# A change to a kernel

A Trainium2 kernel in raw Bass. Each change is traced through the code before it is run; then its result is given, and at the end why.

## The inputs

From the reference program:

~~~python
kernel_name = 'mk_sandwich_d1_jaxref_r8_17b569'
_drawn_inputs = setup_inputs
def setup_inputs(seed: int=0):
    np.random.seed(seed)
    _w = jnp.asarray
    def _L0_attn_setup():
        import jax, jax.numpy as jnp
        import numpy as np
        K_FACTOR = 0.5
        key = jax.random.key(seed)
        k1, k2, k3, k4 = jax.random.split(key, 4)
        B, S, H, I = (1, 256, 512, 1376)
        x = jax.random.normal(k1, (B, S, H), dtype=jnp.float32)
        w_gate = jax.random.normal(k2, (I, H), dtype=jnp.float32) * 0.02
        w_up = jax.random.normal(k3, (I, H), dtype=jnp.float32) * 0.02
        w_down = jax.random.normal(k4, (H, I), dtype=jnp.float32) * 0.02
        return {'x': x, 'w_gate': w_gate, 'w_up': w_up, 'w_down': w_down}
    _L0_attn_in = _L0_attn_setup()
    def _L0_ffn_setup():
        import jax, jax.numpy as jnp
        import numpy as np
        BLOCK = 128
        def weight_dequant(w, scale, block=BLOCK):
            O, I = w.shape
            wb = w.reshape(O // block, block, I // block, block)
            return (wb * scale[:, None, :, None]).reshape(O, I)
        key = jax.random.key(seed)
        k1, k2, k3 = jax.random.split(key, 3)
        B, S, D_IN, D_OUT = (4, 256, 512, 512)
        x = jax.random.normal(k1, (B, S, D_IN), dtype=jnp.float32)
        weight = jax.random.normal(k2, (D_OUT, D_IN), dtype=jnp.float32)
        weight_scale = jax.random.uniform(k3, (D_OUT // BLOCK, D_IN // BLOCK), dtype=jnp.float32, minval=0.5, maxval=1.5)
        return {'x': x, 'weight': weight, 'weight_scale': weight_scale}
    _L0_ffn_in = _L0_ffn_setup()
    _d = {'L0_attn_x': _L0_attn_in['x'], 'L0_attn_w_gate': _L0_attn_in['w_gate'], 'L0_attn_w_up': _L0_attn_in['w_up'], 'L0_attn_w_down': _L0_attn_in['w_down'], 'L0_ffn_weight': _L0_ffn_in['weight'], 'L0_ffn_weight_scale': _L0_ffn_in['weight_scale']}
    _x0 = _d['L0_attn_x']
    _d['L0_attn_x'] = jax.random.normal(jax.random.fold_in(jax.random.key(seed), 1), (1, 2048, 512), dtype=_x0.dtype)
    del _x0
    return _d
def setup_inputs(seed=0):
    import zlib
    import numpy as np
    out = dict(_drawn_inputs(seed))
    spreads = {}
    factors = {}
    for name, (base, spread) in spreads.items():
        noise = np.random.default_rng([zlib.crc32(name.encode()), seed]).standard_normal(out[name].shape)
        drawn = base * np.exp(spread * noise) if base else spread * noise
        out[name] = jnp.asarray(drawn.astype(out[name].dtype))
    for name, factor in factors.items():
        out[name] = (out[name] * factor).astype(out[name].dtype)
    return out
~~~

## The kernel

This version passes the check below. Parts that the changes do not touch are left out, as marked.

~~~python
from contextlib import ExitStack
import concourse.bass as bass
from concourse import mybir
ALU = mybir.AluOpType
ACT = mybir.ActivationFunctionType
F32 = mybir.dt.float32
F32R = mybir.dt.float32r
BF16 = mybir.dt.bfloat16
I32 = mybir.dt.int32
I8 = mybir.dt.int8
P = 128
BANK = 512
EPS = 1e-5
MEDIAN_PER_MEAN = 0.8145
SPACING_PER_MEAN = 1.2666e-3
GAINS = (1.0, 0.8, 0.5, 0.4, 0.25, 0.3)
COUNTS = len(GAINS) + 1
WINDOW = 8
def sandwich_kernel(nc: bass.Bass, x: bass.AP, w_gate_t: bass.AP, w_up_t: bass.AP, w_down_t: bass.AP,
                    w_lin_t: bass.AP, lin_scale_t: bass.AP, out: bass.AP):
    TOKENS, H = x.shape
    INNER = w_gate_t.shape[1]
    TILES = TOKENS // P
    KC = H // P
    DROP = INNER // 2
    BLOCKS = -(-INNER // P)
    LAST = INNER - (BLOCKS - 1) * P
    BANKS = [(b, min(BANK, INNER - b)) for b in range(0, INNER, BANK)]
    GROUPS = [(b, min(4, BLOCKS - b)) for b in range(0, BLOCKS, 4)]
    NG = len(GROUPS)
    DOWN_LOAD = 2
    PADS = WINDOW - 1
# ... lines 33 to 36 left out
    with ExitStack() as ctx:
        def sb(name, shape, dt):
            return ctx.enter_context(nc.sbuf_tensor(name, shape, dt))
        def ps(name, width):
            return ctx.enter_context(nc.psum_tensor(name, [P, width], F32))
        def sem(name):
            return ctx.enter_context(nc.semaphore(name))
# ... lines 44 to 47 left out
        def raw_and_low(name, shape):
            words = shape[1] * shape[2]
            raw = weights_low[:, taken[0]:taken[0] + words].rearrange("p (c n) -> p c n", c=shape[1])
            low = nc.alloc_sbuf_tensor_at(name + "_lo", shape, F32R, offset=low_at + 4 * taken[0])
            taken[0] += words
            return raw, low
# ... lines 54 to 56 left out
        lin_raw, lin_lo = raw_and_low("lin", [P, KC, H])
# ... lines 58 to 60 left out
        lin_hi = sb("lin_hi", [P, KC, H], F32R)
        lin_scale = sb("lin_scale", [P, KC * KC], F32)
        x_in = sb("x_in", [P, 2, H], F32)
        x_res = sb("x_res", [P, 2, H], F32)
# ... lines 65 to 72 left out
        normed = sb("normed", [P, H], F32)
        x2_hat = sb("x2_hat", [P, H], F32)
        x2T_hi = sb("x2T_hi", [P, H], F32R)
        x2T_lo = sb("x2T_lo", [P, H], F32R)
# ... lines 77 to 104 left out
            def __init__(self, name):
                self.parts = sb(name + "_parts", [P, 6], F32)
                self.mean_var = sb(name + "_mean_var", [P, 2], F32)
                self.var_eps = sb(name + "_var_eps", [P, 1], F32)
                self.rstd = sb(name + "_rstd", [P, 1], F32)
                self.taken = sem(name + "_stats_taken")
                self.ready = sem(name + "_rstd_ready")
        ln_in, ln_mlp, ln_mid, ln_lin = (Stats("ln_" + n) for n in ("in", "mlp", "mid", "lin"))
        ps_gate = ps("ps_gate", 3 * BANK)
        ps_up = ps("ps_up", 3 * BANK)
        ps_lin = ps("ps_lin", BANK)
        ps_down = ps("ps_down", BANK)
        FLAG = 3 * BANK - 2
# ... lines 118 to 128 left out
        lin_scaled, lin_hi_ready, lin_lo_ready = sem("lin_scaled"), sem("lin_hi_ready"), sem("lin_lo_ready")
# ... lines 130 to 136 left out
        product_ready, masked_ready = sem("product_ready"), sem("masked_ready")
        mT_done, mT_hi_ready, mT_lo_ready = sem("mT_done"), sem("mT_hi_ready"), sem("mT_lo_ready")
        down_done, down_read = sem("down_done"), sem("down_read")
        x2_hat_ready = sem("x2_hat_ready")
        x2T_done, x2T_hi_ready, x2T_lo_ready = sem("x2T_done"), sem("x2T_hi_ready"), sem("x2T_lo_ready")
        lin_done, lin_read, out_ready = sem("lin_done"), sem("lin_read"), sem("out_ready")
        def each_iteration(eng, iteration):
            def known(i):
                iteration(i, i % 2, lambda d: 0 <= i + d < TILES)
            for i in range(4):
                known(i)
            with eng.Fori(2, TILES // 2 - 1) as pair:
                for b in range(2):
                    iteration(pair * 2 + b, b, lambda d: True)
            for i in range(TILES - 2, TILES + 2):
                known(i)
        EARLY_DOWN = COUNTS - 1
        def wait(eng, semaphore, value):
            if not isinstance(value, int) or value > 0:
                eng.wait_ge(semaphore, value)
        block = ctx.enter_context(nc.Block())
        @block.sync
        def _(sp):
            def load_x_in(n, b):
                sp.dma_start(x_in[:, b, :], x_tiles[n]).then_inc(x_in_loaded[b], 16)
            def load_x_res(n, b):
                sp.dma_start(x_res[:, b, :], x_tiles[n]).then_inc(x_res_loaded[b], 16)
            load_x_in(0, 0)
            for c in range(KC):
                sp.dma_start(gate_raw[:, c, :], w_gate_t[c * P:(c + 1) * P, :]).then_inc(gate_loaded[c], 16)
            load_x_in(1, 1)
            for c in range(KC):
                sp.dma_start(up_raw[:, c, :], w_up_t[c * P:(c + 1) * P, :]).then_inc(up_loaded[c], 16)
            full = (BLOCKS - 1) * P
            for n, c0 in enumerate(range(0, BLOCKS - 1, DOWN_LOAD)):
                c1 = min(c0 + DOWN_LOAD, BLOCKS - 1)
                sp.dma_start(down_raw[:, c0:c1, :],
                             w_down_t[c0 * P:c1 * P, :].rearrange("(c p) h -> p c h", p=P)
                             ).then_inc(down_loaded[n], 16)
            sp.dma_start(down_raw[0:LAST, BLOCKS - 1, :], w_down_t[full:INNER, :]).then_inc(down_loaded[-1], 16)
            load_x_res(0, 0)
            load_x_res(1, 1)
            sp.dma_start(lin_scale[:, :], lin_scale_t.rearrange("(o n) -> o n", o=1).to_broadcast([P, KC * KC])
                         ).then_inc(lin_loaded, 16)
            sp.dma_start(lin_raw[:, :, :], w_lin_t.rearrange("(c p) h -> p c h", p=P)).then_inc(lin_loaded, 16)
            def iteration(i, b, has):
                if has(2):
                    sp.wait_ge(xT_done, i + 1)
                    load_x_in(i + 2, b)
                if has(-2):
                    sp.wait_ge(out_ready, i - 1)
                    sp.dma_start(out_tiles[i - 2], x_res[:, b, :]).then_inc(out_stored[b], 16)
                    if has(0):
                        sp.wait_ge(out_stored[b], (i - b) * 8)
                        load_x_res(i, b)
            each_iteration(sp, iteration)
            for b in range(2):
                sp.wait_ge(out_stored[b], 16 * (TILES // 2))
        @block.gpsimd
        def _(pool):
            nc.gpsimd.memset(ident[:, :], 0.0).then_inc(pool_set, 1)
            nc.gpsimd.memset(eps_col[:, :], EPS).then_inc(pool_set, 1)
            nc.gpsimd.memset(neg_half[:, :], -0.5).then_inc(pool_set, 1)
            pool.wait_ge(pool_set, 3)
            nc.gpsimd.affine_select(out=ident[:, :], in_=ident[:, :], compare_op=ALU.not_equal, fill=1.0, base=0,
                                    pattern=[[-1, P]], channel_multiplier=1).then_inc(ident_ready, 1)
            def rstd(ln, n):
                pool.wait_ge(ln.taken, n + 1)
                nc.gpsimd.tensor_tensor(ln.var_eps[:, :], ln.mean_var[:, 1:2], eps_col[:, :], ALU.add)
                pool.drain()
                nc.gpsimd.tensor_tensor(ln.rstd[:, :], ln.var_eps[:, :], neg_half[:, :], ALU.pow).then_inc(ln.ready, 1)
            def low_part(lo, raw, hi):
                return nc.gpsimd.tensor_tensor(lo, raw, hi.bitcast(F32), ALU.subtract)
            def iteration(i, b, has):
                if has(-2):
                    rstd(ln_mlp, i - 2)
                    rstd(ln_mid, i - 2)
                    rstd(ln_lin, i - 2)
                if has(2):
                    rstd(ln_in, i + 2)
                if has(-2):
                    pool.wait_ge(lin_read, i - 1)
                    nc.gpsimd.tensor_tensor(x_res[:, b, :], x_res[:, b, :], normed[:, :],
                                            ALU.add).then_inc(out_ready, 1)
            rstd(ln_in, 0)
            rstd(ln_in, 1)
            def down_low(blocks):
                for c in blocks:
                    rows = min(P, INNER - c * P)
                    pool.wait_ge(down_hi_ready, c + 1)
                    low_part(down_lo[0:rows, c, :], down_raw[0:rows, c, :],
                             down_hi[0:rows, c, :]).then_inc(down_lo_ready, 1)
            def lin_low():
                pool.wait_ge(lin_loaded, 32)
                lin_blocks = lin_raw.rearrange("p c (o n) -> p (c o) n", n=P)
                nc.gpsimd.tensor_tensor(lin_blocks, lin_blocks,
                                        lin_scale[:, :].unsqueeze(2).to_broadcast([P, KC * KC, P]),
                                        ALU.mult).then_inc(lin_scaled, 1)
                pool.wait_ge(lin_hi_ready, 1)
                low_part(lin_lo[:, :, :], lin_raw, lin_hi[:, :, :]).then_inc(lin_lo_ready, 1)
            def with_low_parts(i, b, has):
                iteration(i, b, has)
                if isinstance(i, int) and i == 0:
                    down_low(range(EARLY_DOWN))
                if isinstance(i, int) and i == 1:
                    down_low(range(EARLY_DOWN, BLOCKS))
                    lin_low()
            each_iteration(pool, with_low_parts)
        @block.scalar
        def _(act):
            def high_part(hi, src):
                return nc.scalar.activation(hi, src, ACT.Copy)
            def gate_high(c):
                act.wait_ge(gate_loaded[c], 16)
                high_part(gate_hi[:, c, :], gate_raw[:, c, :]).then_inc(gate_hi_ready, 1)
            def xT_high(n):
                act.wait_ge(xT_done, n + 1)
                high_part(xT_hi[:, :], ps_down[:, :]).then_inc(xT_hi_ready, 1)
            act.wait_ge(consts_ready, 1)
            nc.scalar.activation(moved[:, :], ones[:, :], ACT.Silu)
            gate_high(0)
            xT_high(0)
            for c in range(1, KC):
                gate_high(c)
            def up_high(c):
                act.wait_ge(up_loaded[c], 16)
                high_part(up_hi[:, c, :], up_raw[:, c, :]).then_inc(up_hi_ready, 1)
            def down_high(c):
                rows = min(P, INNER - c * P)
                act.wait_ge(down_loaded[c // DOWN_LOAD], 16)
                high_part(down_hi[0:rows, c, :], down_raw[0:rows, c, :]).then_inc(down_hi_ready, 1)
            up_high(0)
            up_high(1)
            def iteration(i, b, has):
                first = isinstance(i, int) and i == 0
                second = isinstance(i, int) and i == 1
                def count(k):
                    act.wait_ge(thr_ready, i * COUNTS + k + 1)
                    nc.scalar.activation(signs[:, :], mag[:, b, 0:INNER + PADS], ACT.Sign, bias=thr[:, :],
                                         scale=-1.0, accum_out=signed[:, :]).then_inc(counted, 1)
                def mT_high(g):
                    c0, cn = GROUPS[g]
                    act.wait_ge(mT_done, (i - 1) * NG + g + 1)
                    if g == 0:
                        wait(act, down_done, i - 1)
                    high_part(mT_hi[:, c0 * P:(c0 + cn) * P], ps_gate[:, c0 * P:(c0 + cn) * P]
                              ).then_inc(mT_hi_ready, 1)
                if has(0):
                    act.wait_ge(gate_done, i + 1)
                    wait(act, masked_ready, i - 1)
                    nc.scalar.activation(gated[:, b, :], ps_gate[:, 0:INNER], ACT.Silu).then_inc(silu_ready, 1)
                    if first:
                        up_high(2)
                    act.wait_ge(silu_ready, i + 1)
                    nc.scalar.activation(mag[:, b, 0:INNER], gated[:, b, :], ACT.Abs,
                                         accum_out=mag_sum[:, :]).then_inc(mag_ready, 1)
                    if first:
                        up_high(3)
                    count(0)
                if first:
                    xT_high(1)
                if has(-2):
                    act.wait_ge(x2T_done, i - 1)
                    high_part(x2T_hi[:, :], ps_lin[:, :]).then_inc(x2T_hi_ready, 1)
                if has(0):
                    count(1)
                if first:
                    down_high(0)
                if has(1) and not first:
                    xT_high(i + 1)
                if has(-1):
                    mT_high(0)
                for k in range(2, COUNTS):
                    if has(0):
                        count(k)
                    if has(-1) and k - 1 < NG:
                        mT_high(k - 1)
                    if first:
                        down_high(k - 1)
                    if second and EARLY_DOWN + k - 2 < BLOCKS:
                        down_high(EARLY_DOWN + k - 2)
                if second:
                    act.wait_ge(lin_scaled, 1)
                    high_part(lin_hi[:, :, :], lin_raw).then_inc(lin_hi_ready, 1)
            assert NG < COUNTS and BLOCKS <= EARLY_DOWN + COUNTS - 2
            each_iteration(act, iteration)
        @block.vector
        def _(dve):
            V = nc.vector
            for b in range(2):
                V.memset(mag[:, b, INNER:INNER + WINDOW], 3e38)
# ... lines 328 to 333 left out
            V.memset(ps_gate[:, INNER:3 * BANK], 0.0).then_inc(consts_ready, 1)
            def take_stats(ln, src):
                V.bn_stats(ln.parts[:, :], src)
                dve.drain()
                V.bn_aggr(ln.mean_var[:, :], ln.parts[:, :]).then_inc(ln.taken, 1)
            def normalise(dst, src, ln, n):
                dve.wait_ge(ln.ready, n + 1)
                return V.tensor_scalar(dst, src, ln.mean_var[:, 0:1], ln.rstd[:, :], ALU.subtract, ALU.mult)
            def low_part(lo, src, hi):
                return V.tensor_tensor(lo, src, hi.bitcast(F32), ALU.subtract)
            def stats_in(n, b):
                dve.wait_ge(x_in_loaded[b], (n - b) * 8 + 16)
                take_stats(ln_in, x_in[:, b, :])
            def x_hat(n, b):
                normalise(x_in[:, b, :], x_in[:, b, :], ln_in, n).then_inc(x_hat_ready, 1)
            def xT_low(n):
                dve.wait_ge(xT_hi_ready, n + 1)
                low_part(xT_lo[:, :], ps_down[:, :], xT_hi[:, :]).then_inc(xT_lo_ready, 1)
            def exact_search(b):
                a = mag[:, b, 0:INNER]
# ... lines 354 to 392 left out
                dve.drain()
            def up_low(c):
                dve.wait_ge(up_hi_ready, c + 1)
                low_part(up_lo[:, c, :], up_raw[:, c, :], up_hi[:, c, :]).then_inc(up_lo_ready, 1)
            stats_in(0, 0)
            x_hat(0, 0)
            for c in range(KC):
                dve.wait_ge(gate_hi_ready, c + 1)
                low_part(gate_lo[:, c, :], gate_raw[:, c, :], gate_hi[:, c, :]).then_inc(gate_lo_ready, 1)
                if c == 0:
                    xT_low(0)
            for c in range(KC - 1):
                up_low(c)
            stats_in(1, 1)
            x_hat(1, 1)
            def iteration(i, b, has):
                first = isinstance(i, int) and i == 0
                def start_threshold():
                    dve.wait_ge(mag_ready, i + 1)
                    V.tensor_scalar(step[:, :], step_unit[:, :], mag_sum[:, :], None, ALU.mult)
                    V.tensor_scalar(thr[:, :], mag_sum[:, :], MEDIAN_PER_MEAN / INNER, None,
                                    ALU.mult).then_inc(thr_ready, 1)
                def move_threshold(k):
                    dve.wait_ge(counted, i * COUNTS + k + 1)
                    V.tensor_scalar(moves[:, :], signed[:, :], signed[:, :], (PADS + 0.5) ** 2, ALU.mult, ALU.is_gt)
                    V.scalar_tensor_tensor(thr_new[:, :], signed[:, :], step[:, k:k + 1], thr[:, :],
                                           ALU.mult, ALU.add)
                    dve.drain()
                    V.copy_predicated(thr[:, :], moves[:, :], thr_new[:, :]).then_inc(thr_ready, 1)
                def mT_low(g):
                    c0, cn = GROUPS[g]
                    cols = slice(c0 * P, (c0 + cn) * P)
                    dve.wait_ge(mT_hi_ready, (i - 1) * NG + g + 1)
                    low_part(mT_lo[:, cols], ps_gate[:, cols], mT_hi[:, cols]).then_inc(mT_lo_ready, 1)
                def first_residual():
                    wait(dve, out_ready, i - 2)
                    normalise(normed[:, :], ps_down[:, :], ln_mlp, i - 2).then_inc(down_read, 1)
                    dve.drain()
                    dve.wait_ge(x_res_loaded[b], (i - b) * 8)
                    V.tensor_tensor(x_res[:, b, :], x_res[:, b, :], normed[:, :], ALU.add)
                def second_norm():
                    wait(dve, x2T_done, i - 2)
                    normalise(x2_hat[:, :], x_res[:, b, :], ln_mid, i - 2).then_inc(x2_hat_ready, 1)
                def x2T_low():
                    dve.wait_ge(x2T_hi_ready, i - 1)
                    low_part(x2T_lo[:, :], ps_lin[:, :], x2T_hi[:, :]).then_inc(x2T_lo_ready, 1)
                if has(-2):
                    dve.wait_ge(down_done, i - 1)
                    take_stats(ln_mlp, ps_down[:, :])
                if has(-2) and not has(0):
                    first_residual()
                    dve.drain()
                    take_stats(ln_mid, x_res[:, b, :])
                    second_norm()
                if has(-1):
                    dve.wait_ge(counted, i * COUNTS)
                    wait(dve, mT_done, (i - 1) * NG)
                    V.scalar_tensor_tensor(masked[:, :], mag[:, 1 - b, 0:INNER], thr[:, :], mag[:, 1 - b, 0:INNER],
                                           ALU.is_le, ALU.mult)
                    dve.drain()
                    V.max(top[:, 1:], masked[:, :])
                if has(-2) and has(0):
                    first_residual()
                if has(-1):
                    dve.drain()
                    V.tensor_scalar(pick[:, 0, :], top[:, 1:], thr[:, :], None, ALU.is_equal, ALU.add,
                                    accum_out=at_thr[:, :])
                    if has(-2) and has(0):
# ... lines 461 to 463 left out
                    if has(-2) and has(0):
                        V.bn_aggr(ln_mid.mean_var[:, :], ln_mid.parts[:, :]).then_inc(ln_mid.taken, 1)
                    dve.drain()
                    V.scalar_tensor_tensor(pick[:, 0, :], slot_of[:, :], slot[:, :], top[:, 1:], ALU.is_equal,
                                           ALU.mult, accum_out=drop_at[:, :])
                    V.scalar_tensor_tensor(pick[:, 1, :], slot_of[:, :], slot[:, :], top[:, 0:WINDOW], ALU.is_equal,
                                           ALU.mult, accum_out=above[:, :])
                    dve.drain()
                    V.tensor_tensor(flat[:, 0:1], drop_at[:, :], above[:, :], ALU.is_ge)
                    V.tensor_scalar(flat[:, 1:2], above[:, :], 0.0, None, ALU.is_equal)
                    dve.drain()
                    V.scalar_tensor_tensor(bad[:, :], top[:, WINDOW:].to_broadcast([P, 2]), thr[:, :], flat[:, :],
                                           ALU.is_ge, ALU.add).then_inc(bad_ready, 1)
                    dve.drain()
                if has(-2) and has(0):
                    second_norm()
                if has(-2) and not has(0):
                    x2T_low()
                if has(0):
                    start_threshold()
                if first:
                    up_low(KC - 1)
                if has(-1):
                    dve.wait_ge(flag_done, i)
                    V.tensor_copy(bad_rows[:, :], flag_sum)
                    dve.drain()
                    unsettled = dve.value_load(bad_rows[0:1, 0:1], min_val=0, max_val=2 * P)
                    with dve.If(unsettled > 0):
# ... lines 492 to 494 left out
                if has(0):
                    move_threshold(0)
                if first:
                    xT_low(1)
                if has(-2) and has(0):
                    x2T_low()
                if has(0):
                    move_threshold(1)
                if has(1) and not first:
                    xT_low(i + 1)
                if has(-1):
                    mT_low(0)
                if has(0):
                    move_threshold(2)
                if has(-1):
                    mT_low(1)
                if has(0):
                    dve.wait_ge(up_done, i + 1)
                    V.tensor_tensor(gated[:, b, :], gated[:, b, :], ps_up[:, 0:INNER],
                                    ALU.mult).then_inc(product_ready, 1)
                    move_threshold(3)
                if has(-1):
                    mT_low(2)
                if has(-2):
                    dve.wait_ge(lin_done, i - 1)
                    take_stats(ln_lin, ps_lin[:, :])
                if has(0):
                    move_threshold(4)
                if has(2) and not first:
                    stats_in(i + 2, b)
                if has(0):
                    for k in range(5, len(GAINS)):
                        move_threshold(k)
                if first:
                    stats_in(2, 0)
                if has(2):
                    x_hat(i + 2, b)
                if has(-2):
                    normalise(normed[:, :], ps_lin[:, :], ln_lin, i - 2).then_inc(lin_read, 1)
            each_iteration(dve, iteration)
        @block.tensor
        def _(pe):
            def product(parts, lhs_hi, lhs_lo, first, last):
                for dst, rhs_hi, rhs_lo in parts:
                    nc.tensor.matmul(dst, lhs_hi, rhs_hi, start=first, stop=False)
                    nc.tensor.matmul(dst, lhs_hi, rhs_lo, start=False, stop=False)
                for dst, rhs_hi, _ in parts:
                    mm = nc.tensor.matmul(dst, lhs_lo, rhs_hi, start=False, stop=last)
                return mm
            def transpose_rows(dst, src):
                for c in range(KC):
                    last = nc.tensor.transpose(dst[:, c * P:(c + 1) * P], src[:, c * P:(c + 1) * P], ident[:, :])
                return last
            def xT(n, b):
                pe.wait_ge(x_hat_ready, n + 1)
                transpose_rows(ps_down, x_in[:, b, :]).then_inc(xT_done, 1)
            def wide(dst, w_hi, w_lo, c):
                k = slice(c * P, (c + 1) * P)
                cols = [slice(c0, c0 + cn) for c0, cn in BANKS]
                return product([(dst[:, s], w_hi[:, c, s], w_lo[:, c, s]) for s in cols],
                               xT_hi[:, k], xT_lo[:, k], c == 0, c == KC - 1)
            pe.wait_ge(ident_ready, 1)
            xT(0, 0)
            def iteration(i, b, has):
                first = isinstance(i, int) and i == 0
                if has(0):
                    pe.wait_ge(xT_hi_ready, i + 1)
                    pe.wait_ge(xT_lo_ready, i + 1)
                    wait(pe, mT_lo_ready, (i - 1) * NG)
                    if first:
                        pe.wait_ge(consts_ready, 1)
                    for c in range(KC):
                        if first:
                            pe.wait_ge(gate_hi_ready, c + 1)
                            pe.wait_ge(gate_lo_ready, c + 1)
                        last = wide(ps_gate, gate_hi, gate_lo, c)
                    last.then_inc(gate_done, 1)
                    wait(pe, product_ready, i)
                def up(c):
                    if first:
                        pe.wait_ge(up_hi_ready, c + 1)
                        pe.wait_ge(up_lo_ready, c + 1)
                    return wide(ps_up, up_hi, up_lo, c)
                def flag():
                    pe.wait_ge(bad_ready, i)
                    if has(0):
                        pe.wait_ge(silu_ready, i + 1)
                    nc.tensor.matmul(flag_sum, ones[:, :], bad[:, :], start=True, stop=True).then_inc(flag_done, 1)
                def linear():
                    pe.wait_ge(x2T_hi_ready, i - 1)
                    pe.wait_ge(x2T_lo_ready, i - 1)
                    if isinstance(i, int) and i == 2:
                        pe.wait_ge(lin_hi_ready, 1)
                        pe.wait_ge(lin_lo_ready, 1)
                    for c in range(KC):
                        k = slice(c * P, (c + 1) * P)
                        last = product([(ps_lin[:, :], lin_hi[:, c, :], lin_lo[:, c, :])], x2T_hi[:, k], x2T_lo[:, k],
                                       c == 0, c == KC - 1)
                    last.then_inc(lin_done, 1)
                at_end = isinstance(i, int) and i == 1
                if has(0):
                    up(0)
                if has(-1) and has(0) and not at_end:
                    flag()
                if has(0):
                    up(1)
                if has(-2):
                    pe.wait_ge(x2_hat_ready, i - 1)
                    wait(pe, lin_read, i - 2)
                    transpose_rows(ps_lin, x2_hat).then_inc(x2T_done, 1)
                if has(-2) and not has(0):
                    linear()
                if has(-1) and not has(0):
                    flag()
                if has(0):
                    up(2)
                    up(3).then_inc(up_done, 1)
                if at_end:
                    flag()
                if has(1):
                    if first:
                        pe.wait_ge(xT_lo_ready, 1)
                    wait(pe, down_read, i - 1)
                    xT(i + 1, 1 - b)
                if has(-1):
                    pe.wait_ge(masked_ready, i)
                    for c0, cn in GROUPS:
                        for c in range(c0, c0 + cn):
# ... lines 623 to 625 left out
                        last.then_inc(mT_done, 1)
                if has(-2) and has(0):
                    linear()
                if has(-1):
                    if has(1):
                        pe.wait_ge(xT_lo_ready, i + 2)
                    else:
                        pe.wait_ge(down_read, i - 1)
                    for g, (c0, cn) in enumerate(GROUPS):
                        pe.wait_ge(mT_hi_ready, (i - 1) * NG + g + 1)
                        pe.wait_ge(mT_lo_ready, (i - 1) * NG + g + 1)
                        for c in range(c0, c0 + cn):
                            rows = min(P, INNER - c * P)
                            k = slice(c * P, (c + 1) * P)
                            if isinstance(i, int) and i == 1:
                                pe.wait_ge(down_hi_ready, c + 1)
                                pe.wait_ge(down_lo_ready, c + 1)
                            last = product([(ps_down[:, :], down_hi[0:rows, c, :], down_lo[0:rows, c, :])],
                                           mT_hi[0:rows, k], mT_lo[0:rows, k], c == 0, c == BLOCKS - 1)
                    last.then_inc(down_done, 1)
            each_iteration(pe, iteration)
def kernel(L0_attn_x, L0_attn_w_gate, L0_attn_w_up, L0_attn_w_down, L0_ffn_weight, L0_ffn_weight_scale):
    import numpy as np
    import concourse.bacc as bacc
    from concourse.bass_utils import run_bass_kernel_spmd
    nc = bacc.Bacc("TRN2", target_bir_lowering=False, num_devices=1)
    x = np.asarray(L0_attn_x)
    arrays = {
        "x": x.reshape(-1, x.shape[-1]),
        "w_gate_t": np.ascontiguousarray(np.asarray(L0_attn_w_gate).T),
        "w_up_t": np.ascontiguousarray(np.asarray(L0_attn_w_up).T),
        "w_down_t": np.ascontiguousarray(np.asarray(L0_attn_w_down).T),
        "w_lin_t": np.ascontiguousarray(np.asarray(L0_ffn_weight).T),
        "lin_scale_t": np.ascontiguousarray(np.asarray(L0_ffn_weight_scale).T).reshape(-1),
    }
    aps = [nc.dram_tensor(n + "_dram", a.shape, mybir.dt.from_np(a.dtype), kind="ExternalInput").ap()
           for n, a in arrays.items()]
    out = nc.dram_tensor("out_dram", arrays["x"].shape, F32, kind="ExternalOutput").ap()
    sandwich_kernel(nc, *aps, out)
    r = run_bass_kernel_spmd(nc, [{n + "_dram": a for n, a in arrays.items()}], core_ids=[0])
    return r.results[0]["out_dram"].reshape(x.shape)
~~~

## The check

Each version is built for the chip and then run in the instruction-level simulator with its race detector on. The run must end, and the outputs must be finite and agree with the reference within bounds. A version can fail by a data race, a semaphore race, a deadlock, NaN or inf, wrong values, a read of memory that it has not written, or a refusal by the build. The simulator fills memory that was never written with NaN and refuses most reads of bytes that still belong to an earlier tile. The race detector takes semaphore waits and drains, with what follows from them, as order. Queue order serves between TensorE's matmuls and transposes, except in the row-tile case below; on another engine it does not order a compute instruction's write after an earlier compute instruction's read, whatever the distance. It also counts as data races, when nothing orders them, two engines on one PSUM bank and 32-partition quadrant, reads included; two matmuls from different row tiles of one tiling mode into one bank and quadrant; and two Pool instructions in which different Q7 cores both read or both write the same 16 partitions, the cores being counted from each operand's start partition. A wait on an engine's compute instruction covers its earlier compute instructions. Most reads of SBUF or PSUM bytes last written under another tensor's name are refused, padding included.

## Change 1, to the kernel above

~~~diff
--- before.py
+++ after.py
@@ -151,6 +151,18 @@
             for i in range(TILES - 2, TILES + 2):
                 known(i)
         EARLY_DOWN = COUNTS - 1
+        def is_number(i):
+            return isinstance(i, int)
+        def is_first(i):
+            return is_number(i) and i == 0
+        def is_second(i):
+            return is_number(i) and i == 1
+        def is_tail(i):
+            return is_number(i) and i == TILES
+        def is_last(i):
+            return is_number(i) and i == TILES + 1
+        def x2T_bank(i):
+            return ps_up[:, 0:H] if is_last(i) else ps_lin[:, :]
         def wait(eng, semaphore, value):
             if not isinstance(value, int) or value > 0:
                 eng.wait_ge(semaphore, value)
@@ -207,17 +219,30 @@
                 nc.gpsimd.tensor_tensor(ln.rstd[:, :], ln.var_eps[:, :], neg_half[:, :], ALU.pow).then_inc(ln.ready, 1)
             def low_part(lo, raw, hi):
                 return nc.gpsimd.tensor_tensor(lo, raw, hi.bitcast(F32), ALU.subtract)
+            def second_residual(n, b):
+                pool.wait_ge(lin_read, n + 1)
+                nc.gpsimd.tensor_tensor(x_res[:, b, :], x_res[:, b, :], normed[:, :], ALU.add).then_inc(out_ready, 1)
             def iteration(i, b, has):
+                if is_first(i):
+                    down_low(range(EARLY_DOWN))
+                if is_second(i):
+                    down_low(range(EARLY_DOWN, BLOCKS))
+                    scale_lin()
                 if has(-2):
                     rstd(ln_mlp, i - 2)
                     rstd(ln_mid, i - 2)
+                if is_number(i) and i == 2:
+                    lin_low()
+                if has(0) and has(-2):
                     rstd(ln_lin, i - 2)
                 if has(2):
                     rstd(ln_in, i + 2)
-                if has(-2):
-                    pool.wait_ge(lin_read, i - 1)
-                    nc.gpsimd.tensor_tensor(x_res[:, b, :], x_res[:, b, :], normed[:, :],
-                                            ALU.add).then_inc(out_ready, 1)
+                if has(0) and has(-2):
+                    second_residual(i - 2, b)
+                if is_last(i):
+                    rstd(ln_lin, i - 3)
+                    second_residual(i - 3, 1 - b)
+                    rstd(ln_lin, i - 2)
             rstd(ln_in, 0)
             rstd(ln_in, 1)
             def down_low(blocks):
@@ -226,22 +251,16 @@
                     pool.wait_ge(down_hi_ready, c + 1)
                     low_part(down_lo[0:rows, c, :], down_raw[0:rows, c, :],
                              down_hi[0:rows, c, :]).then_inc(down_lo_ready, 1)
-            def lin_low():
+            def scale_lin():
                 pool.wait_ge(lin_loaded, 32)
                 lin_blocks = lin_raw.rearrange("p c (o n) -> p (c o) n", n=P)
                 nc.gpsimd.tensor_tensor(lin_blocks, lin_blocks,
                                         lin_scale[:, :].unsqueeze(2).to_broadcast([P, KC * KC, P]),
                                         ALU.mult).then_inc(lin_scaled, 1)
-                pool.wait_ge(lin_hi_ready, 1)
+            def lin_low():
+                pool.wait_ge(lin_hi_ready, KC)
                 low_part(lin_lo[:, :, :], lin_raw, lin_hi[:, :, :]).then_inc(lin_lo_ready, 1)
-            def with_low_parts(i, b, has):
-                iteration(i, b, has)
-                if isinstance(i, int) and i == 0:
-                    down_low(range(EARLY_DOWN))
-                if isinstance(i, int) and i == 1:
-                    down_low(range(EARLY_DOWN, BLOCKS))
-                    lin_low()
-            each_iteration(pool, with_low_parts)
+            each_iteration(pool, iteration)
         @block.scalar
         def _(act):
             def high_part(hi, src):
@@ -265,11 +284,9 @@
                 rows = min(P, INNER - c * P)
                 act.wait_ge(down_loaded[c // DOWN_LOAD], 16)
                 high_part(down_hi[0:rows, c, :], down_raw[0:rows, c, :]).then_inc(down_hi_ready, 1)
-            up_high(0)
-            up_high(1)
+            for c in range(KC - 1):
+                up_high(c)
             def iteration(i, b, has):
-                first = isinstance(i, int) and i == 0
-                second = isinstance(i, int) and i == 1
                 def count(k):
                     act.wait_ge(thr_ready, i * COUNTS + k + 1)
                     nc.scalar.activation(signs[:, :], mag[:, b, 0:INNER + PADS], ACT.Sign, bias=thr[:, :],
@@ -281,28 +298,33 @@
                         wait(act, down_done, i - 1)
                     high_part(mT_hi[:, c0 * P:(c0 + cn) * P], ps_gate[:, c0 * P:(c0 + cn) * P]
                               ).then_inc(mT_hi_ready, 1)
+                def x2T_high():
+                    act.wait_ge(x2T_done, i - 1)
+                    if is_last(i):
+                        act.wait_ge(lin_done, i - 2)
+                    high_part(x2T_hi[:, :], x2T_bank(i)).then_inc(x2T_hi_ready, 1)
                 if has(0):
                     act.wait_ge(gate_done, i + 1)
                     wait(act, masked_ready, i - 1)
                     nc.scalar.activation(gated[:, b, :], ps_gate[:, 0:INNER], ACT.Silu).then_inc(silu_ready, 1)
-                    if first:
-                        up_high(2)
+                    if is_first(i):
+                        up_high(KC - 1)
                     act.wait_ge(silu_ready, i + 1)
                     nc.scalar.activation(mag[:, b, 0:INNER], gated[:, b, :], ACT.Abs,
                                          accum_out=mag_sum[:, :]).then_inc(mag_ready, 1)
-                    if first:
-                        up_high(3)
+                    if is_second(i):
+                        for c in range(EARLY_DOWN, BLOCKS):
+                            down_high(c)
                     count(0)
-                if first:
+                if is_first(i):
                     xT_high(1)
-                if has(-2):
-                    act.wait_ge(x2T_done, i - 1)
-                    high_part(x2T_hi[:, :], ps_lin[:, :]).then_inc(x2T_hi_ready, 1)
+                if has(-2) and not is_tail(i):
+                    x2T_high()
                 if has(0):
                     count(1)
-                if first:
+                if is_first(i):
                     down_high(0)
-                if has(1) and not first:
+                if has(1) and not is_first(i):
                     xT_high(i + 1)
                 if has(-1):
                     mT_high(0)
@@ -311,14 +333,15 @@
                         count(k)
                     if has(-1) and k - 1 < NG:
                         mT_high(k - 1)
-                    if first:
+                    if is_first(i):
                         down_high(k - 1)
-                    if second and EARLY_DOWN + k - 2 < BLOCKS:
-                        down_high(EARLY_DOWN + k - 2)
-                if second:
-                    act.wait_ge(lin_scaled, 1)
-                    high_part(lin_hi[:, :, :], lin_raw).then_inc(lin_hi_ready, 1)
-            assert NG < COUNTS and BLOCKS <= EARLY_DOWN + COUNTS - 2
+                    if is_second(i) and k >= COUNTS - KC:
+                        c = k - (COUNTS - KC)
+                        act.wait_ge(lin_scaled, 1)
+                        high_part(lin_hi[:, c, :], lin_raw[:, c, :]).then_inc(lin_hi_ready, 1)
+                if is_tail(i):
+                    x2T_high()
+            assert NG < COUNTS and KC <= COUNTS - 2 and EARLY_DOWN <= BLOCKS
             each_iteration(act, iteration)
         @block.vector
         def _(dve):
@@ -404,9 +427,10 @@
             for c in range(KC - 1):
                 up_low(c)
             stats_in(1, 1)
+            up_low(KC - 1)
             x_hat(1, 1)
             def iteration(i, b, has):
-                first = isinstance(i, int) and i == 0
+                first = is_first(i)
                 def start_threshold():
                     dve.wait_ge(mag_ready, i + 1)
                     V.tensor_scalar(step[:, :], step_unit[:, :], mag_sum[:, :], None, ALU.mult)
@@ -425,7 +449,7 @@
                     dve.wait_ge(mT_hi_ready, (i - 1) * NG + g + 1)
                     low_part(mT_lo[:, cols], ps_gate[:, cols], mT_hi[:, cols]).then_inc(mT_lo_ready, 1)
                 def first_residual():
-                    wait(dve, out_ready, i - 2)
+                    wait(dve, out_ready, i - 3 if is_last(i) else i - 2)
                     normalise(normed[:, :], ps_down[:, :], ln_mlp, i - 2).then_inc(down_read, 1)
                     dve.drain()
                     dve.wait_ge(x_res_loaded[b], (i - b) * 8)
@@ -435,15 +459,26 @@
                     normalise(x2_hat[:, :], x_res[:, b, :], ln_mid, i - 2).then_inc(x2_hat_ready, 1)
                 def x2T_low():
                     dve.wait_ge(x2T_hi_ready, i - 1)
-                    low_part(x2T_lo[:, :], ps_lin[:, :], x2T_hi[:, :]).then_inc(x2T_lo_ready, 1)
-                if has(-2):
+                    low_part(x2T_lo[:, :], x2T_bank(i), x2T_hi[:, :]).then_inc(x2T_lo_ready, 1)
+                def linear_stats(n):
+                    dve.wait_ge(lin_done, n + 1)
+                    take_stats(ln_lin, ps_lin[:, :])
+                if has(-2) and not is_tail(i):
                     dve.wait_ge(down_done, i - 1)
                     take_stats(ln_mlp, ps_down[:, :])
-                if has(-2) and not has(0):
+                if is_last(i):
                     first_residual()
                     dve.drain()
                     take_stats(ln_mid, x_res[:, b, :])
+                    linear_stats(i - 3)
                     second_norm()
+                    normalise(normed[:, :], ps_lin[:, :], ln_lin, i - 3).then_inc(lin_read, 1)
+                    x2T_low()
+                    linear_stats(i - 2)
+                    dve.wait_ge(out_ready, i - 2)
+                    normalise(normed[:, :], ps_lin[:, :], ln_lin, i - 2)
+                    dve.drain()
+                    V.tensor_tensor(x_res[:, b, :], x_res[:, b, :], normed[:, :], ALU.add).then_inc(out_ready, 1)
                 if has(-1):
                     dve.wait_ge(counted, i * COUNTS)
                     wait(dve, mT_done, (i - 1) * NG)
@@ -477,12 +512,13 @@
                     dve.drain()
                 if has(-2) and has(0):
                     second_norm()
-                if has(-2) and not has(0):
-                    x2T_low()
+                if is_tail(i):
+                    dve.wait_ge(down_done, i - 1)
+                    take_stats(ln_mlp, ps_down[:, :])
                 if has(0):
                     start_threshold()
-                if first:
-                    up_low(KC - 1)
+                if is_second(i):
+                    x_hat(2, 0)
                 if has(-1):
                     dve.wait_ge(flag_done, i)
                     V.tensor_copy(bad_rows[:, :], flag_sum)
@@ -502,6 +538,8 @@
                     move_threshold(1)
                 if has(1) and not first:
                     xT_low(i + 1)
+                if is_tail(i):
+                    first_residual()
                 if has(-1):
                     mT_low(0)
                 if has(0):
@@ -515,9 +553,12 @@
                     move_threshold(3)
                 if has(-1):
                     mT_low(2)
-                if has(-2):
-                    dve.wait_ge(lin_done, i - 1)
-                    take_stats(ln_lin, ps_lin[:, :])
+                if is_tail(i):
+                    take_stats(ln_mid, x_res[:, b, :])
+                    second_norm()
+                    x2T_low()
+                if has(-2) and has(0):
+                    linear_stats(i - 2)
                 if has(0):
                     move_threshold(4)
                 if has(2) and not first:
@@ -527,9 +568,9 @@
                         move_threshold(k)
                 if first:
                     stats_in(2, 0)
-                if has(2):
+                if has(2) and not first:
                     x_hat(i + 2, b)
-                if has(-2):
+                if has(-2) and has(0):
                     normalise(normed[:, :], ps_lin[:, :], ln_lin, i - 2).then_inc(lin_read, 1)
             each_iteration(dve, iteration)
         @block.tensor
@@ -556,7 +597,7 @@
             pe.wait_ge(ident_ready, 1)
             xT(0, 0)
             def iteration(i, b, has):
-                first = isinstance(i, int) and i == 0
+                first = is_first(i)
                 if has(0):
                     pe.wait_ge(xT_hi_ready, i + 1)
                     pe.wait_ge(xT_lo_ready, i + 1)
@@ -583,29 +624,33 @@
                 def linear():
                     pe.wait_ge(x2T_hi_ready, i - 1)
                     pe.wait_ge(x2T_lo_ready, i - 1)
-                    if isinstance(i, int) and i == 2:
-                        pe.wait_ge(lin_hi_ready, 1)
+                    if is_number(i) and i == 2:
+                        pe.wait_ge(lin_hi_ready, KC)
                         pe.wait_ge(lin_lo_ready, 1)
                     for c in range(KC):
                         k = slice(c * P, (c + 1) * P)
                         last = product([(ps_lin[:, :], lin_hi[:, c, :], lin_lo[:, c, :])], x2T_hi[:, k], x2T_lo[:, k],
                                        c == 0, c == KC - 1)
                     last.then_inc(lin_done, 1)
-                at_end = isinstance(i, int) and i == 1
+                at_end = is_second(i)
+                def transpose_second_norm():
+                    pe.wait_ge(x2_hat_ready, i - 1)
+                    if is_last(i):
+                        pe.wait_ge(product_ready, TILES)
+                    else:
+                        wait(pe, lin_read, i - 2)
+                    transpose_rows(x2T_bank(i), x2_hat).then_inc(x2T_done, 1)
                 if has(0):
                     up(0)
-                if has(-1) and has(0) and not at_end:
+                if has(-1) and not at_end:
                     flag()
                 if has(0):
                     up(1)
-                if has(-2):
-                    pe.wait_ge(x2_hat_ready, i - 1)
-                    wait(pe, lin_read, i - 2)
-                    transpose_rows(ps_lin, x2_hat).then_inc(x2T_done, 1)
-                if has(-2) and not has(0):
+                if has(-2) and not is_tail(i):
+                    transpose_second_norm()
+                if is_last(i):
+                    pe.wait_ge(lin_read, i - 2)
                     linear()
-                if has(-1) and not has(0):
-                    flag()
                 if has(0):
                     up(2)
                     up(3).then_inc(up_done, 1)
@@ -634,15 +679,19 @@
                     for g, (c0, cn) in enumerate(GROUPS):
                         pe.wait_ge(mT_hi_ready, (i - 1) * NG + g + 1)
                         pe.wait_ge(mT_lo_ready, (i - 1) * NG + g + 1)
+                        if is_tail(i) and g == NG - 1:
+                            transpose_second_norm()
                         for c in range(c0, c0 + cn):
                             rows = min(P, INNER - c * P)
                             k = slice(c * P, (c + 1) * P)
-                            if isinstance(i, int) and i == 1:
+                            if is_second(i):
                                 pe.wait_ge(down_hi_ready, c + 1)
                                 pe.wait_ge(down_lo_ready, c + 1)
                             last = product([(ps_down[:, :], down_hi[0:rows, c, :], down_lo[0:rows, c, :])],
                                            mT_hi[0:rows, k], mT_lo[0:rows, k], c == 0, c == BLOCKS - 1)
                     last.then_inc(down_done, 1)
+                if is_tail(i):
+                    linear()
             each_iteration(pe, iteration)
 def kernel(L0_attn_x, L0_attn_w_gate, L0_attn_w_up, L0_attn_w_down, L0_ffn_weight, L0_ffn_weight_scale):
     import numpy as np
~~~

### Trace

1. Diff in order.
   - Predicates `is_first`, `is_second`, `is_tail` (i=16) and `is_last` (i=17), plus `x2T_bank`, which gives ps_up[:,0:512] at 17 and ps_lin otherwise.
   - Pool: down_low moves ahead of the rstd calls, lin work splits into scale_lin (i=1) and lin_low (i=2), and the last residuals are reordered.
   - ACT: up_high(2), up_high(3), down_high(6..10), four lin_hi pieces and x2T_high move.
   - DVE: up_low(3) and x_hat(2) move. The tail postpones ln_mlp stats, first_residual, ln_mid stats and second_norm. The last trip also does linear 14 and the final add.
   - PE: flag(16) is earlier, transpose 14 sits inside the down product, and linear(14) ends trip 16.

2. Sizes: TILES=16, KC=4, BLOCKS=11, NG=3, COUNTS=7, EARLY_DOWN=6. Trips are 0..3, then 4..13 in the loop, then 14..17. At 16, has(-2) and has(-1) hold and has(0) does not. At 17 only has(-2) holds. The new assert reads 3<7, 4<=5, 6<=11 and is true. The helpers down_low, scale_lin and lin_low are defined before `each_iteration(pool, iteration)` runs.

3. Can the prologue hang on `up_low(KC - 1)` before `x_hat(1, 1)`? It needs up_hi_ready 4. ACT issues up_high(3) after SiLU 0, which needs gate_done 1. That gate needs gate_lo_ready 4 and xT_lo_ready 1, both earlier on DVE. Nothing there needs x_hat(1), so no cycle forms.

4. Trip 0, Pool: down_low(0..5) waits down_hi_ready up to 6. ACT supplies these after count(1)..count(6), which need only move_threshold(0..5). Then rstd(ln_in,2) waits taken 3, given by stats_in(2,0) at the end of DVE trip 0. DVE no longer runs x_hat(2) there, so x_hat_ready is 2 after trip 0.

5. Trip 1: x_hat(2,0) follows start_threshold and raises x_hat_ready to 3. PE's xT(2) needs that 3 after up(3) and flag. DVE waits flag_done only after x_hat(2). ln_in.mean_var is overwritten by stats_in(3,1) later, with drains between, and Pool's rstd 3 waits taken 4. The counts at the end of trip 1 are x_hat_ready 4 and ln_in.taken 4, as before.

6. lin path: ACT issues down_high(6..10) before count(0), so Pool's down_low finishes and scale_lin gives lin_scaled 1. At k=3,4,5,6 ACT writes lin_hi c=0..3, giving lin_hi_ready 4. Pool's lin_low at trip 2 waits KC=4 before writing lin_lo, so every ACT read of lin_raw precedes it. PE at i=2 waits 4 and lin_lo_ready 1. Pool reaches lin_low after rstd mlp 0 and mid 0, neither of which needs linear. ln_lin 0 comes afterwards.

7. Trip 14 as a middle trip: the rstd order (mlp, mid, lin, in), second_residual(12), linear_stats(12) and the lin_read increment keep their former order. The waits hold the same values.

8. Trip 16, PE: flag waits bad_ready 16. The DVE work before it waited counted 112, which covers SiLU 15. Transposes into ps_gate follow masked_ready 16. PE then waits down_read 15, which comes from first_residual after the flag section. At g=2 it waits mT_hi 48 and mT_lo 48, then x2_hat_ready 15 and lin_read 14, and transposes into ps_lin. DVE issues mT_low(2) before second_norm, so the order agrees. The open accumulation in ps_down lies in another bank. ACT's x2T_high(14) follows mT_high(2), then linear(14) gives lin_done 15.

9. Trip 16, DVE, in issue order: `take_stats(ln_mlp, ps_down[:, :])` on down_done 15; the flag section; first_residual. The last holds normalise into normed, `dve.drain()`, the x_res_loaded[0] 128 wait, then `V.tensor_tensor(x_res[:, b, :], x_res[:, b, :], normed[:, :], ALU.add)`. After it come mT_low(0), mT_low(1), mT_low(2), then `take_stats(ln_mid, x_res[:, b, :])`, whose bn_stats reads x_res[:,0].

10. What orders that read after the write? The old path and the is_last path both put `dve.drain()` between them. In the tail the three mT_low calls contain no drain, and move_threshold, which has one, is skipped because has(0) is false. take_stats drains only after bn_stats has read.

11. Do the waits inside mT_low close it? They are on mT_hi_ready 46, 47, 48. ACT's mT_high needs mT_done 46..48 and down_done 15. PE's transposes need masked_ready 16, which precedes first_residual. The down_read increment sits on the normalise, ahead of the add. The increments mT_lo_ready 46..48 follow the add, but DVE waits on nothing derived from them before bn_stats. No semaphore chain covers the add.

12. The Trainium skill on VectorE says its pipeline flush does not make a same-engine read-after-write safe, and reports that one intervening DVE op removed the measured staleness. Three ops stand between here, so silicon would likely read fresh bytes. The stated detector counts waits and drains as order, and queue order only for TensorE. By that wording the pair is an unordered write and read of x_res[:,0]. Its text on distance names only a write after a read, so some doubt remains.

13. Trip 17: DVE waits down_done 16 and out_ready 14, adds, drains, takes ln_mid, and takes linear 14 stats on lin_done 15. second_norm gives x2_hat_ready 16, and the normalise gives lin_read 15. PE's transpose into ps_up waits product_ready 16, covering DVE's last ps_up read. ACT waits x2T_done 16 and lin_done 15 before overwriting x2T_hi. PE's linear(15) waits lin_read 15, after both DVE reads of ps_lin.

14. Closing residuals: Pool does ln_lin 14 (taken 15, ready 15), second_residual(14) on lin_read 15, then ln_lin 15. DVE waits out_ready 15 before rewriting normed, and drains before its own add. Its increment to 16 is ordered after Pool's 15, so SP's waits for 15 and 16 are each met one way. No cycle appears.

15. exact_search and the masked/top lines of iteration are partly left out; nothing rests on them. Every wait resolves, and the ps_up reuse is closed by `pe.wait_ge(product_ready, TILES)`. The one unclosed place is the drainless x_res write then bn_stats read at trip 16, present on every run. The forecast is a data race there; if the detector accepts distance for a read after a write, the version would pass.

Verdict before the run: it fails with a data race (chance of passing: 42 in 100).

### Result

The version failed with a data race.

~~~text
RaceCondition: Single-core race (core 0)
READ(x_res) without proper synchronization with prior op WRITE(x_res) which is DVE instruction #806, but this READ is only synchronized with DVE instructions through #805.
Prior Instruction I-2186 : DVE TensorTensor wait:S[x_res_loaded0]>=128 out=[dt.float32@x_res_set:[[1024, 128], [1, 512]]] in=[dt.float32@x_res_set:[[1024, 128], [1, 512]], dt.float32@normed_set:[[512, 128], [1, 512]]] op=AluOpType.add 
Current Instruction I-2193 : DVE BNStats out=[dt.float32@ln_mid_parts_set:[[6, 128], [1, 6]]] in=[dt.float32@x_res_set:[[1024, 128], [1, 512]]] 
~~~

## Trying a fix

Steps 9 to 11 found this fault: I-2186, DVE #806, is `first_residual`'s add at trip 16, and I-2193 is ln_mid's `bn_stats`, ordered only through #805. A drain immediately before that `take_stats` covers the add; trip 17 already has one.

~~~diff
--- before.py
+++ after.py
@@ -555,4 +555,5 @@
                     mT_low(2)
                 if is_tail(i):
+                    dve.drain()
                     take_stats(ln_mid, x_res[:, b, :])
                     second_norm()
~~~

The drain makes every earlier DVE instruction, the add included, finish before `bn_stats` reads x_res. It waits on no other engine and changes no count, so no cycle arises. The risk is a fault hidden in trip 17, where ps_up is reused and both Pool and DVE raise out_ready; the waits on product_ready 16, lin_done 15, lin_read 15 and out_ready 15 appear to close those pairs. Chance of passing: 89 in 100.

The patched version passed the check.

The run confirms that the drain satisfies the checker at trip 16, and that no second fault which the check detects was hidden in trip 17; the patched version was not run on a chip. The patch cures the fault and keeps the whole change. It also makes `bn_stats` wait for the three `mT_low` calls. By the printed code, a drain directly after the tail's `first_residual()` would cover the add too, without that wait; it was not run.

## Why change 1 failed

The deciding rule is the check's: only waits and drains, with what follows from them, order a DVE read after a DVE write. Before the change the tail ran `first_residual()`, `dve.drain()` and `take_stats(...)` together, and the middle trips drained under has(-1).

The VectorE page of the Trainium skill says one intervening DVE op removed the staleness in the pairs it measured. Three stand here, so a chip would likely read fresh data. This pair was not run on a chip, so the drain mainly satisfies the checker.

The trace in hindsight. The forecast was right, and steps 9 to 11 decided it. The message settles step 12's doubt that distance might serve a read after a write.

Step 15 is false where it says of the left-out parts "nothing rests on them": steps 8 and 11 use `masked_ready` 16, and step 11 places it before `first_residual`, yet its increment is not among the printed lines. The finding stands, since every left-out DVE line comes above the tail's `first_residual()` call or in a helper called above it, and a signal issued before the add cannot cover the add. Step 7 lists an `in` call among the rstd calls of trip 14, but `has(2)` does not hold there, so no ln_in rstd runs; nothing turned on it. The patched version shows that the remaining reorderings meet the simulator's check.

To carry over. When a change splits a DVE write from its DVE reader and moves them to separate places in an iteration, check on each special trip that a drain, or a wait that follows from that write or from a later compute instruction of the same engine, still lies between; intervening DVE ops and waits on unrelated semaphores do not satisfy this checker.
